# Attention block with a shared feed-forward and top-2 routed experts

A Trainium2 kernel in raw Bass, and a series of changes to it. Each change is traced through the code, then its result is given.

The kernel normalises 4096 tokens of width 256, runs attention, a shared feed-forward, and 43 routed expert tiles of 256, 128 or 64 rows, with matmuls on fp16 high and low parts. Routed tile j has step number R0 + j, with R0 = 8, and uses the buffers of its parity: weights `w_fc` and `w_pj`, biases `b_fc` and `b_pj`. The sync engine loads them, reading the tile's expert from `tab_e` and skipping loads where the expert equals that of tile j - 2. The tensor engine multiplies, the scalar engine applies `gelu`, the vector engine splits and evicts, and gpsimd scatters rows to `tokens_y`. Hand-written semaphores order all of it: `s_mm1` and `s_gelu` gain 4 per tile, `s_mm2` and `s_ev` gain 2, and each weight or bias load semaphore gains 16 per tile of its parity, counted by `nth`.

## The inputs

The reference program's inputs, by name, type and shape:

~~~text
L0_attn_q: float32 [8, 512, 256]
L0_attn_k: float32 [1, 1024, 256]
L0_attn_v: float32 [1, 1024, 256]
L0_attn_scale_factor: float32 [1]
L0_attn_dropout_p: float32 [1]
L0_ffn_Wfc_s: float32 [256, 1024]
L0_ffn_bfc_s: float32 [1024]
L0_ffn_Wproj_s: float32 [1024, 256]
L0_ffn_bproj_s: float32 [256]
L0_ffn_Wr: float32 [256, 8]
L0_ffn_Wfc: float32 [8, 256, 1024]
L0_ffn_bfc: float32 [8, 1024]
L0_ffn_Wproj: float32 [8, 1024, 256]
L0_ffn_bproj: float32 [8, 256]
~~~

## The kernel

This version passes the check below. Parts that the changes do not touch are left out, as marked.

~~~python
from contextlib import ExitStack, contextmanager
import concourse.bass as bass
from concourse import mybir
TOKENS, D = 4096, 256
BATCH, QLEN, KEYS = 8, 512, 1024
HID, EXPERTS, TOP = 1024, 8, 2
P = 128
TILE = 256
SUB = TILE // P
DC = D // P
HC = HID // P
BANKS = 4
SHARED = TOKENS // TILE
UNIT = 64
UNIT_SHIFT = 6
UNITS = (TOKENS * TOP + EXPERTS * (UNIT - 1)) // UNIT
HALVES, QUARTERS = EXPERTS, EXPERTS - 1
FULLS = (UNITS - 2 * HALVES - QUARTERS) // 4
SMALL = HALVES + QUARTERS
ROUTED = FULLS + SMALL
Q0, MIXED = 2 * HALVES, 2 * SMALL
KINDS = ((0, 0, FULLS, TILE), (1, FULLS, FULLS + HALVES, P), (2, FULLS + HALVES, ROUTED, UNIT))
CAP = TOKENS + P
SPARE = EXPERTS * CAP
QT = TOKENS // P
KC = KEYS // P
KH = KC // 2
WS = 256.0
EPS = 1e-5
ROW = 2 * D
ROWX = ROW + 4
QUADS = 4
QW = ROW // QUADS
NA = 8
R0 = NA
S3 = NA + ROUTED
GATHERS = 4
WARM = 31
X_LOADS = ((0, 1), (1, 1), (2, 2), (4, 4), (8, 4), (12, 4))
def size_of(j):
    if j % 2 == 0 or j >= MIXED:
        return TILE
    return P if j < Q0 else UNIT
def moe_attention_block(nc, q, k, v, wfc_s, bfc_s, wproj_s, bproj_s, wr, wfc, bfc, wproj, bproj, out):
    f32, f16 = mybir.dt.float32, mybir.dt.float16
    i32, u32 = mybir.dt.int32, mybir.dt.uint32
    ALU = mybir.AluOpType
    ACT = mybir.ActivationFunctionType
    AX = mybir.AxisListType.X
    ds = bass.ds
    x_rows = q.rearrange("b s d -> (b s) d")
    out_rows = out.rearrange("b s d -> (b s) d")
# ... lines 53 to 58 left out
    def dram(name, shape, dt):
        return nc.dram_tensor(name, shape, dt, kind="Internal").ap()
    slots_x = dram("slots_x", (SPARE + TILE, ROWX), f16)
    tokens_y = dram("tokens_y", (TOP * TOKENS + TOP, D), f32)
    bias_e = dram("bias_e", (EXPERTS, D + 1), f32)
    key_scale = dram("key_scale", (SHARED, SUB * D), f32)
    wpack = dram("wpack", (EXPERTS * P, 4 * 2048), f16)
    k_pass = dram("k_pass", (KEYS, ROW), f16)
    bfct_d = dram("bfct_d", (P, EXPERTS * HC), f32)
    ctx = ExitStack()
    with ctx:
        def sb(name, shape, dt):
            return ctx.enter_context(nc.sbuf_tensor(name, shape, dt))
        def sem(name):
            return ctx.enter_context(nc.semaphore(name))
        def sem2(name):
            return [sem(name + "_even"), sem(name + "_odd")]
        def sb2(name, shape, dt):
            return [sb(name + str(n), shape, dt) for n in range(2)]
        ident_h = sb("ident_h", [P, P], f16)
        ident_f = sb("ident_f", [P, P], f32)
# ... lines 80 to 115 left out
        w_shared = sb2("w_shared", [P, 4096], f16)
        b_rows = sb("b_rows", [EXPERTS * HC + HC, P], f32)
        b_t = sb("b_t", [P, EXPERTS * HC + HC], f32)
        b_fc = sb2("b_fc", [P, HC], f32)
        b_pj = sb2("b_pj", [P, D + 1], f32)
        tail = sb2("tail", [P, SUB, 2], f32)
        to_i = sb2("to_i", [P, SUB], i32)
        b_pj_s = b_pj[0][0:EXPERTS, 0:D]
        b_both = sb("b_both", [EXPERTS, D + 1], f32)
        h32 = sb("h32", [P, HC, TILE], f32)
        h_split = sb2("h_split", [P, 2, HC, TILE], f16)
        cnt = sb("cnt", [P, EXPERTS], f32)
        cnt_i = sb("cnt_i", [P, EXPERTS], i32)
# ... lines 129 to 147 left out
        step_r = sb("step_r", [1, ROUTED], f32)
        tab_e = sb("tab_e", [1, ROUTED], i32)
        tab_x = sb("tab_x", [1, ROUTED], i32)
        tab_pad = sb("tab_pad", [1, EXPERTS], i32)
# ... lines 152 to 166 left out
        k_quad = [t[:, :].bitcast(f16).rearrange("p (t n) -> p t n", n=QW) for t in prob]
        w_fc = w_split
        w_pj = [t[:, :].bitcast(f16) for t in w_stage]
        k_split = [t[:, :, :, :].rearrange("p h c n -> p (h c n)").rearrange("p (c n) -> p c n", c=KH) for t in p_t]
        stages = [t[:, :] for t in w_stage] + [y_rows[:, :, :, :].rearrange("p g k d -> p (g k d)"),
# ... lines 172 to 174 left out
        ps_h = ctx.enter_context(nc.psum_tensor("ps_h", [P, BANKS * 512], f32))
        ps_v = ctx.enter_context(nc.psum_tensor("ps_v", [P, 1024], f32))
        ps_t = ctx.enter_context(nc.psum_tensor("ps_t", [P, 1024], f32))
# ... lines 178 to 182 left out
        def lg_ps(bank):
            return bank[:, 0:SUB * 2 * EXPERTS]
        def rk_ps(bank):
            return bank[:, 32:32 + SUB * EXPERTS]
        cn_ps = side[0][:, 48:48 + EXPERTS]
        bt_ps = misc[:, 128:128 + EXPERTS * HC + HC]
        s_const = sem("s_const")
        s_bias_in = sem("s_bias_in")
# ... lines 191 to 201 left out
        s_xs_in = sem2("s_xs_in")
        s_wfc_in = sem2("s_wfc_in")
        s_bfc_in = sem2("s_bfc_in")
        s_wpj_in = sem2("s_wpj_in")
        s_bpjx_in = sem2("s_bpjx_in")
        s_kv_in = sem2("s_kv_in")
        s_sc_in = sem2("s_sc_in")
# ... lines 209 to 241 left out
        s_mm1 = sem("s_mm1")
        s_gelu = sem("s_gelu")
        s_hhi = sem("s_hhi")
        s_hlo = sem("s_hlo")
        s_mm2 = sem("s_mm2")
        s_ev = sem("s_ev")
        s_kv_hi = sem("s_kv_hi")
        s_kv_lo = sem("s_kv_lo")
# ... lines 250 to 267 left out
        LNA, RA, RB, TABLE = 5, 9, 6, 50
        CONSTS = 19
        COUNT_READ, PAD_ROWS = 5, 6
        def chain(eng, s, start):
            at = [start]
            def settle():
                wait_ge(eng, s, at[0])
            def link(ins, wait=False):
                ins.then_inc(s, 1)
                at[0] = at[0] + 1
                if wait:
                    settle()
            return link, settle
        def wait_ge(eng, s, value):
            eng.wait_ge(s, value)
            eng.nop(nofuse=True)
        @contextmanager
        def pairs(eng, first, end):
            with eng.Fori(0, (end - first) // 2) as m:
                yield eng.snap(m * 2 + first)
        def nth(n, par, each=16):
            return (n - par) * (each // 2) + each
        def rows(ap, first, n):
            return ap[ds(first, n), :].rearrange("(a p) d -> p a d", p=P)
        JOBS = 2 * EXPERTS
        SLOW = 10
        def scale_slot(n):
            return 2 * n if n < SLOW else 2 * SLOW + (n - SLOW) + (n - SLOW) // 3
        def hi_slot(n):
            return 2 * n + 1 if n < SLOW else scale_slot(n)
        def lo_slot(n, half):
            return 2 * n + 2 + half if n < SLOW else scale_slot(n) + 2
        LATE = list(range(NA * SUB, QT)) + list(range(NA * SUB))
        SUMS = (range(0, 5), range(5, 10), range(10, 15), range(15, 20), range(20, 24), range(24, 28), range(28, 32), ())
        def scattered(j, par, mixed):
            if mixed:
                return j * 24 + par * 8
            return j * 32 - 16 * SMALL
        def x_half(i, hl):
            return x_split[i % 3][:, :, 0:ROW].rearrange("p a (f h c) -> p h a f c", h=2, c=DC)[:, hl]
        def k_half(h, hl):
            return k_split[h].rearrange("p k (f h c) -> p h k f c", h=2, c=DC)[:, hl]
        def k_rowwise(h):
            return prob[h][:, :].rearrange("p (k c f) -> p k f c", k=KH, c=DC)
        def by_chunk(t):
            return t[:, :, :].rearrange("p a (c f) -> p a f c", c=DC)
        HH = HID // 2
        def half_cols(w, h, at=0):
            return w[:, at:at + DC * HID].rearrange("p (c n) -> p c n", c=DC)[:, :, h * HH:(h + 1) * HH]
        block = ctx.enter_context(nc.Block())
        @block.sync
        def _(sp):
            def load_x(n):
                first, count = X_LOADS[n]
                sp.dma_start(acc[:, first * SUB:(first + count) * SUB, :], rows(x_rows, first * TILE, count * TILE)
                             ).then_inc(s_x_in[n], 16)
            def load_job(n):
                if n == 0:
                    for c in range(DC):
                        wait_ge(sp, s_w0_lo[c], 1)
                elif n == 1:
                    wait_ge(sp, s_wlo, 2)
                elif n == 2:
                    wait_ge(sp, s_kv_lo, 3)
                elif n == 3:
                    wait_ge(sp, s_hlo, BANKS * NA)
                else:
                    wait_ge(sp, s_wlo, 2 * (n - 2))
                if n < EXPERTS:
                    src = wfc_rows[n * D:(n + 1) * D, :].rearrange("(c p) n -> p c n", p=P)
                else:
                    src = wproj_rows[(n - EXPERTS) * HID:(n - EXPERTS + 1) * HID, :].rearrange("(c p) n -> p c n", p=P)
                sp.dma_start(stages[n % 4].rearrange("p (c n) -> p c n", c=DC if n < EXPERTS else HC), src
                             ).then_inc(s_w_in[n % 4], 16)
            def store_job(n):
                wait_ge(sp, s_wlo, 2 * (n + 2))
                if n < EXPERTS:
                    dst = wpack[n * P:(n + 1) * P, 0:4096]
                else:
                    dst = wpack[(n - EXPERTS) * P:(n - EXPERTS + 1) * P, 4096:8192]
                sp.dma_start(dst, splits[n % 4]).then_inc(s_w_out[n % 4], 16)
            def store_row(i):
                par = i % 2
                wait_ge(sp, s_xn, 2 * i + 2)
                sp.dma_start(key_scale[i:i + 1, :], xn[par][0:1, :, :].rearrange("p a d -> p (a d)")
                             ).then_inc(s_row_out[par], 16)
            def load_scale(b):
                for par in range(2):
                    wait_ge(sp, s_row_out[par], 16 * (b + 1))
                if b >= 2:
                    wait_ge(sp, s_mul, 4 * (b - 1))
                src = key_scale[2 * b:2 * b + 2, :].rearrange("r n -> (r n)")
                sp.dma_start(scale_b[b % 2][:, :], src.partition_broadcast(P)).then_inc(s_sc_in[b % 2], 16)
            load_x(0)
            for h in range(2):
                sp.dma_start(half_cols(w_stage[0], h),
                             wfc_s[:, h * HH:(h + 1) * HH].rearrange("(c p) n -> p c n", p=P)).then_inc(s_w0_in[h], 16)
            sp.dma_start(wr32[:, :, :], wr.rearrange("(c p) e -> p c e", p=P)).then_inc(s_wr_in, 16)
            sp.dma_start(b_rows[0:EXPERTS * HC, :], bfc_rows).then_inc(s_bias_in, 16)
            sp.dma_start(b_rows[EXPERTS * HC:, :], bfc_s_rows).then_inc(s_bias_in, 16)
            load_x(1)
            sp.dma_start(w_stage[1][:, :].rearrange("p (c n) -> p c n", c=HC),
                         wproj_s.rearrange("(c p) n -> p c n", p=P)).then_inc(s_wproj_in, 16)
            sp.dma_start(b_pj_s[:, :], bproj_s.partition_broadcast(EXPERTS)).then_inc(s_bpj_in, 16)
            sp.dma_start(b_both[:, 0:D], bproj).then_inc(s_bpj_in, 16)
            load_x(2)
            wait_ge(sp, s_const, CONSTS)
            for a in range(SUB):
                sp.dma_start(rows(slots_x, SPARE + a * P, P), zeros[:, :, :]).then_inc(s_pad, 16)
            store_row(0)
            for n in range(2):
                sp.dma_start(prob[n][:, :].rearrange("p (c n) -> p c n", c=KH), rows(k_rows, n * KH * P, KH * P)
                             ).then_inc(s_kv_in[0], 16)
            load_job(0)
            wait_ge(sp, s_bt, 1)
            sp.dma_start(bfct_d, b_t[:, 0:EXPERTS * HC]).then_inc(s_bt_out, 16)
            wait_ge(sp, s_bias, 1)
            sp.dma_start(bias_e, b_both[:, :]).then_inc(s_bias_e, 16)
            load_x(3)
            store_row(1)
            for i in range(1, NA):
                if i == 1:
                    load_scale(0)
                if i == 2:
                    sp.dma_start(v_stage, rows(v_rows, 0, KEYS)).then_inc(s_kv_in[1], 16)
                if i == 3:
                    load_x(4)
                if i == 4:
                    load_scale(1)
                if i == 5:
                    load_x(5)
                if i in (3, 4):
                    h = i - 3
                    wait_ge(sp, s_kv_lo, h + 1)
                    sp.dma_start(rows(k_pass, h * KH * P, KH * P), k_split[h]).then_inc(s_k_out[h], 16)
                if i in (4, 5):
                    h = i - 4
                    wait_ge(sp, s_k_out[h], 16)
                    for qd in range(QUADS):
                        src = k_pass[h * KH * P:(h + 1) * KH * P, qd * QW:(qd + 1) * QW].rearrange("(b t) f -> t b f", t=32)
                        sp.dma_start(k_quad[h][qd * 32:(qd + 1) * 32, :, :], src).then_inc(s_k_in[h], 16)
                store_row(i + 1)
                if i == 1:
                    load_job(1)
                if i == 6:
                    load_job(2)
            def expert_of(j):
                return sp.value_load(tab_e[0:1, ds(j, 1)], min_val=0, max_val=EXPERTS - 1)
            held = [sp.alloc_register(f"held{n}") for n in range(2)]
            other = [sp.alloc_register(f"other{n}") for n in range(2)]
            row_at = [sp.alloc_register(f"row_at{n}") for n in range(2)]
            def load_fc(j, par, first=False):
                if not first:
                    wait_ge(sp, s_mm1, BANKS * (R0 + j - 1))
                e = expert_of(j)
                if not first:
                    sp.reg_alu(other[par], held[par], e, ALU.subtract)
                sp.reg_mov(held[par], e)
                def load():
                    sp.dma_start(w_fc[par][:, :], wpack[ds(e * P, P), 0:4096]).then_inc(s_wfc_in[par], 16)
                    if not first:
                        wait_ge(sp, s_gelu, BANKS * (R0 + j - 1))
                    sp.dma_start(b_fc[par][:, :], bfct_d[:, ds(e * HC, HC)]).then_inc(s_bfc_in[par], 16)
                if first:
                    load()
                else:
                    with sp.If(sp.snap(other[par]) != 0):
                        load()
                    with sp.Else():
                        sp.sem_inc(s_wfc_in[par], 16)
                        wait_ge(sp, s_gelu, BANKS * (R0 + j - 1))
                        sp.sem_inc(s_bfc_in[par], 16)
            def load_pj(j, par, first=False):
                if not first:
                    wait_ge(sp, s_mm2, 2 * (R0 + j - 1))
                else:
                    wait_ge(sp, s_bias_e, 16)
                e = sp.snap(held[par], min_val=0, max_val=EXPERTS - 1)
                def load():
                    sp.dma_start(w_pj[par][:, :], wpack[ds(e * P, P), 4096:8192]).then_inc(s_wpj_in[par], 16)
                    if not first:
                        wait_ge(sp, s_ev, 2 * (R0 + j - 1))
                    sp.dma_start(b_pj[par][:, :], bias_e[ds(e, 1), :].rearrange("e n -> (e n)").partition_broadcast(P)
                                 ).then_inc(s_bpjx_in[par], 16)
                if first:
                    load()
                else:
                    with sp.If(sp.snap(other[par]) != 0):
                        load()
                    with sp.Else():
                        sp.sem_inc(s_wpj_in[par], 16)
                        wait_ge(sp, s_ev, 2 * (R0 + j - 1))
                        sp.sem_inc(s_bpjx_in[par], 16)
            def load_slots(j, par, n, first=False):
                if not first:
                    wait_ge(sp, s_xt2, j - 1)
                r = sp.value_load(tab_x[0:1, ds(j, 1)], min_val=0, max_val=SPARE)
                sp.reg_mov(row_at[par], r)
                for qd in range(QUADS if first else QUADS // 2):
                    src = slots_x[ds(r, n), qd * QW:(qd + 1) * QW].rearrange("(b t) f -> t b f", t=32)
                    sp.dma_start(x_quad[par][qd * 32:(qd + 1) * 32, 0:n // 32, :], src).then_inc(s_xs_in[par], 16)
            def load_tail(j, par, n, first=False):
                if not first:
                    wait_ge(sp, s_to, j - 1)
                r = sp.snap(row_at[par], min_val=0, max_val=SPARE)
                p = min(n, P)
                sp.dma_start(tail[par][0:p, 0:n // p, :].bitcast(f16),
                             slots_x[ds(r, n), ROW:].rearrange("(a p) d -> p a d", p=p)).then_inc(s_tail[par], 16)
            for u in range(QT):
                k, phase = u // 3, u % 3
                i = NA + 1 + k
                if phase == 1 and i < SHARED:
                    store_row(i)
                if u == 0:
                    load_job(3)
                for n in range(JOBS):
                    if u == lo_slot(n, 1) + 1:
                        store_job(n)
                        if n + 4 < JOBS:
                            load_job(n + 4)
                if u % 4 == 2 and u // 4 + 2 < BATCH:
                    load_scale(u // 4 + 2)
                if u == 24:
                    wait_ge(sp, s_table, PAD_ROWS)
                    for e in range(EXPERTS):
                        first_pad = sp.value_load(tab_pad[0:1, e:e + 1], min_val=0, max_val=SPARE - P)
                        sp.dma_start(rows(slots_x, first_pad, P), zeros[:, :, :]).then_inc(s_pad, 16)
                    sp.dma_start(rows(slots_x, first_pad + P, P), zeros[:, :, :]).then_inc(s_pad, 16)
                if u == 27:
                    wait_ge(sp, s_table, TABLE)
                    wait_ge(sp, s_bt_out, 16)
                    for n in range(4):
                        wait_ge(sp, s_w_out[n], 16 * (EXPERTS // 4))
                    wait_ge(sp, s_w_out[0], 16 * (JOBS // 4))
                    load_fc(0, 0, first=True)
                    for par in range(2):
                        wait_ge(sp, s_scat[par], 32 * SHARED)
                    wait_ge(sp, s_pad, 16 * (EXPERTS + 1 + SUB))
# ... lines 506 to 514 left out
            def body2(j, par, slots=None, this=TILE):
                if j is not LAST:
                    load_fc(j + 1, 1 - par)
                load_tail(j, par, this, first=isinstance(j, int) and j == 1)
                if slots is not None:
                    load_slots(j + 2, par, slots)
                load_pj(j, par, first=isinstance(j, int) and j == 1)
            LAST = ROUTED - 1
            body2(1, 1, slots=P, this=P)
            body2(2, 0, slots=TILE)
            with pairs(sp, 3, Q0 - 1) as j:
                body2(j, 1, slots=P, this=P)
                body2(j + 1, 0, slots=TILE)
            body2(Q0 - 1, 1, slots=UNIT, this=P)
            body2(Q0, 0, slots=TILE)
            with pairs(sp, Q0 + 1, MIXED - 1) as j:
                body2(j, 1, slots=UNIT, this=UNIT)
                body2(j + 1, 0, slots=TILE)
            body2(MIXED - 1, 1, slots=TILE, this=UNIT)
            body2(MIXED, 0, slots=TILE)
            with pairs(sp, MIXED + 1, ROUTED - 2) as j:
                body2(j, 1, slots=TILE)
                body2(j + 1, 0, slots=TILE)
            body2(ROUTED - 2, 1)
            body2(LAST, 0)
            def load_y(p):
                u, n = LATE[p], p % GATHERS
                if p >= GATHERS:
                    wait_ge(sp, s_gated, 2 * (p - GATHERS) + 2)
                sp.dma_start(y_rows[:, n, :, :],
                             tokens_y[u * P * TOP:(u + 1) * P * TOP, :].rearrange("(p k) d -> p k d", k=TOP)
                             ).then_inc(s_gat[n], 16)
            def store_out(u):
                sp.dma_start(out_rows[u * P:(u + 1) * P, :], acc[:, u, :]).then_inc(s_out, 16)
# ... lines 549 to 551 left out
            for g in range(SHARED - NA):
# ... lines 553 to 558 left out
                for a in range(SUB):
                    u = (NA + g) * SUB + a
                    wait_ge(sp, s_gated, 2 * LATE.index(u) + 2)
                    wait_ge(sp, s_ev, 2 * (S3 + g) + a + 1)
                    store_out(u)
            wait_ge(sp, s_out, 16 * QT)
        @block.gpsimd
        def _(pool):
# ... lines 567 to 596 left out
            def inv_std(i):
                par = i % 2
                wait_ge(pool, s_lna, (i + 1) * LNA)
                g.tensor_tensor(rstd[par][:, :], var_eps[par][:, :], neg_half[:, :], ALU.pow).then_inc(s_rstd, 1)
            def split_w_lo(m, piece):
                src, dst = stages[(m - 2) % 4], splits[(m - 2) % 4]
                if piece == 0:
                    wait_ge(pool, s_whi, m)
                at = piece * 1024
                g.tensor_tensor(dst[:, 2048 + at:3072 + at], src[:, at:at + 1024], dst[:, at:at + 1024],
                                ALU.subtract).then_inc(s_wlo, 1)
            def scatter(i):
# ... lines 609 to 641 left out
            def scatter_y(j, par, n=TILE, mixed=False, first=False):
                wait_ge(pool, s_to, j + 1)
                wait_ge(pool, s_ev, 2 * (R0 + j) + 2)
                p = min(n, P)
                for a in range(n // p):
                    if not first or a:
                        wait_ge(pool, s_y_out, scattered(j, par, mixed) + 16 * a)
                    g.indirect_dma_start(tokens_y, bass.IndirectOffsetOnAxis(ap=to_i[par][0:p, a:a + 1], axis=0),
                                         y_sb[par][0:p, a, :], None).then_inc(s_y_out, 16)
            scatter_y(0, 0, mixed=True, first=True)
            scatter_y(1, 1, P, mixed=True)
            with pairs(pool, 2, Q0) as j:
                scatter_y(j, 0, mixed=True)
                scatter_y(j + 1, 1, P, mixed=True)
            with pairs(pool, Q0, MIXED) as j:
                scatter_y(j, 0, mixed=True)
                scatter_y(j + 1, 1, UNIT, mixed=True)
            with pairs(pool, MIXED, ROUTED - 1) as j:
                scatter_y(j, 0)
                scatter_y(j + 1, 1)
            scatter_y(ROUTED - 1, 0)
        @block.scalar
        def _(act):
            def scale_w(m):
                src = stages[(m - 2) % 4]
                act.wait_ge(s_w_in[(m - 2) % 4], 16 * ((m - 2) // 4 + 1))
                nc.scalar.mul(src, src, WS).then_inc(s_wsc, 1)
            def split_w_hi(m):
                n = m - 2
                src, dst = stages[n % 4], splits[n % 4]
                act.wait_ge(s_wsc, m - 1)
                if n in (2, 3):
                    act.wait_ge(s_mm2, 2 * NA)
                if n >= 4:
                    act.wait_ge(s_w_out[n % 4], 16 * (n // 4))
                nc.scalar.copy(dst[:, 0:2048], src).then_inc(s_whi, 1)
            def split_x_hi(i):
                par = i % 2
                if i >= 3:
                    act.wait_ge(s_scat[1 - par], 64 * ((i - 3) // 2 + 1))
                    act.wait_ge(s_tr, i - 2)
                act.wait_ge(s_xn, 2 * i + 2)
                nc.scalar.copy(x_half(i, 0), by_chunk(xn[par])).then_inc(s_hl, 1)
            def load_quads(j, par, n):
                act.wait_ge(s_xt2, j - 1)
                act.nop(nofuse=True)
                r = act.value_load(tab_x[0:1, ds(j, 1)], min_val=0, max_val=SPARE)
                for qd in range(QUADS // 2, QUADS):
                    src = slots_x[ds(r, n), qd * QW:(qd + 1) * QW].rearrange("(b t) f -> t b f", t=32)
                    act.dma_start(x_quad[par][qd * 32:(qd + 1) * 32, 0:n // 32, :], src).then_inc(s_xs_in[par], 16)
            def gelu(t, par, bias, first=False, n=TILE, banks=range(BANKS)):
                for b in banks:
                    act.wait_ge(s_mm1, BANKS * t + b + 1)
                    if not first:
                        act.wait_ge(s_hlo, BANKS * (t - 1) + b + 1)
                    for half in range(2):
                        hc = 2 * b + half
                        ins = nc.scalar.activation(h32[:, hc, 0:n], ps_h[:, hc * TILE:hc * TILE + n],
                                                   ACT.Gelu_apprx_tanh, bias=bias[:, hc:hc + 1], scale=1.0 / WS)
                    ins.then_inc(s_gelu, 1)
                    if b == 0 and not (isinstance(t, int) and t < 2):
                        act.wait_ge(s_mm2, 2 * (t - 1))
                    act.wait_ge(s_gelu, BANKS * t + b + 1)
                    nc.scalar.copy(h_split[par][:, 0, 2 * b:2 * b + 2, 0:n], h32[:, 2 * b:2 * b + 2, 0:n]).then_inc(s_hhi, 1)
            b_s = b_t[:, EXPERTS * HC:EXPERTS * HC + HC]
            act.wait_ge(s_const, CONSTS)
            nc.scalar.activation(gap_exp[:, 0:SUB], neg_half[:, :], ACT.Gelu_apprx_tanh).then_inc(s_warm, 1)
# ... lines 709 to 737 left out
            def exp(u):
                par = u % 2
                act.wait_ge(s_nm, u + 1)
                if u >= 2:
                    act.wait_ge(s_inv, u - 1)
                nc.scalar.activation(prob[par][:, :], prob[par][:, :], ACT.Exp, bias=neg_max[par][:, 0:1],
                                     accum_out=row_sum[par][:, 0:1]).then_inc(s_exp, 1)
            def p_hi(u):
                par = u % 2
                for kk in range(2):
                    act.wait_ge(s_pt, 2 * u + kk + 1)
                    if kk == 0 and u >= 2:
                        act.wait_ge(s_pv, u - 1)
                    nc.scalar.copy(p_t[par][:, 0, 4 * kk:4 * kk + 4, :],
                                   ps_t[:, kk * 512:(kk + 1) * 512].rearrange("p (c n) -> p c n", n=P)).then_inc(s_phi, 1)
            def step2(j, par, n=TILE, following=None):
                if following is not None:
                    load_quads(j + 2, par, following)
                act.wait_ge(s_bfc_in[par], nth(j, par))
                gelu(R0 + j, par, b_fc[par], n=n)
            exp(0)
            exp(1)
            for u in range(QT):
                p_hi(u)
                if u == 30:
                    act.wait_ge(s_bfc_in[0], 16)
                    act.wait_ge(s_wlo, 2 * (JOBS + 1))
                    act.wait_ge(s_w_out[2], 16 * (JOBS // 4))
                    gelu(R0, 0, b_fc[0], banks=(0, 1))
                if u % 3 == 1 and NA + 1 + u // 3 < SHARED:
                    split_x_hi(NA + 1 + u // 3)
# ... lines 769 to 775 left out
                if u == 24:
                    act.wait_ge(s_ra, RA * SHARED)
                    act.wait_ge(s_warm, 1)
                    nc.scalar.activation(gap_exp[:, :], gap_all[:, :], ACT.Exp, scale=1.0 / WS).then_inc(s_gexp, 1)
            gelu(R0, 0, b_fc[0], banks=(2, 3))
            load_quads(2, 0, TILE)
            act.wait_ge(s_w_out[3], 16 * (JOBS // 4))
            with pairs(act, 1, Q0 - 1) as j:
                step2(j, 1, P, following=P)
                step2(j + 1, 0, following=TILE)
            step2(Q0 - 1, 1, P, following=UNIT)
            step2(Q0, 0, following=TILE)
            with pairs(act, Q0 + 1, MIXED - 1) as j:
                step2(j, 1, UNIT, following=UNIT)
                step2(j + 1, 0, following=TILE)
            step2(MIXED - 1, 1, UNIT, following=TILE)
            step2(MIXED, 0, following=TILE)
            with pairs(act, MIXED + 1, ROUTED - 2) as j:
                step2(j, 1, following=TILE)
                step2(j + 1, 0, following=TILE)
# ... lines 796 to 801 left out
        def _(dve):
            ve = nc.vector
            def wait_x(i):
                for n, (first, count) in enumerate(X_LOADS):
                    if first == i:
                        dve.wait_ge(s_x_in[n], 16)
                        dve.nop(nofuse=True)
            def copy_xt(i, bank=tr16):
                dve.wait_ge(s_tr, i + 1)
                ve.tensor_copy(x_t[:, i, :, :], bank[:, :].rearrange("p (c n) -> p c n", n=TILE)).then_inc(s_xt, 1)
            def front_a(stat=None, route=None, bank=misc):
                if stat is not None:
                    i, par = stat, stat % 2
                    lna, lna_settle = chain(dve, s_lna, i * LNA)
                    wait_x(i)
                    lna(ve.bn_stats(stats[:, 0, :], acc[:, i * SUB, :]))
                if route is not None:
                    r, rpar = route, route % 2
                    ra, ra_settle = chain(dve, s_ra, r * RA)
                    dve.wait_ge(s_logit, r + 1)
                    ra(ve.tensor_reduce(logits[:, :, :], lg_ps(bank).rearrange("p (a h e) -> p a e h", a=SUB, h=2), AX, ALU.add))
                if stat is not None:
                    lna(ve.bn_stats(stats[:, 1, :], acc[:, i * SUB + 1, :]))
                if route is not None:
# ... lines 826 to 850 left out
            def normalize(i):
                par = i % 2
                dve.wait_ge(s_rstd, i + 1)
                if i >= 2:
                    dve.wait_ge(s_row_out[par], 16 * (i // 2))
                for a in range(SUB):
                    ve.tensor_scalar(xn[par][:, a, :], acc[:, i * SUB + a, :], mean_var[par][:, a, 0:1],
                                     rstd[par][:, a:a + 1], ALU.subtract, ALU.mult).then_inc(s_xn, 1)
            def split_x_lo(i):
                par = i % 2
                wait_ge(dve, s_hl, 2 * i - 1)
                ve.tensor_tensor(x_half(i, 1), by_chunk(xn[par]), x_half(i, 0), ALU.subtract).then_inc(s_hl, 1)
# ... lines 863 to 883 left out
            def front_b(norm=None, split=None, route=None, bank=misc):
                if norm is not None:
                    normalize(norm)
                if route is not None:
                    slots_first(route, bank)
                if split is not None:
                    split_x_lo(split)
                if route is not None:
                    slots_rest(route)
            def split_h(t, par, n=TILE, banks=range(BANKS)):
                for b in banks:
                    dve.wait_ge(s_hhi, BANKS * t + b + 1)
                    ve.tensor_tensor(h_split[par][:, 1, 2 * b:2 * b + 2, 0:n], h32[:, 2 * b:2 * b + 2, 0:n],
                                     h_split[par][:, 0, 2 * b:2 * b + 2, 0:n], ALU.subtract).then_inc(s_hlo, 1)
            def evict_shared(i, t, part=None):
                for a in range(SUB) if part is None else (part,):
                    u = i * SUB + a
                    dve.wait_ge(s_mm2, 2 * t + a + 1)
                    ve.scalar_tensor_tensor(out=acc[:, u, :], in0=ps_y[a][:, :], scalar=1.0 / WS,
                                            in1=acc[:, u, :], op0=ALU.mult, op1=ALU.add).then_inc(s_ev, 1)
            front_a(stat=0)
            normalize(0)
# ... lines 906 to 909 left out
            def split_w0_lo(h):
                dve.wait_ge(s_w0_hi[h], 1)
                ve.scalar_tensor_tensor(out=half_cols(w_shared[0], h, 2048), in0=half_cols(w_stage[0], h), scalar=WS,
                                        in1=half_cols(w_shared[0], h), op0=ALU.mult, op1=ALU.subtract
                                        ).then_inc(s_w0_lo[h], 1)
            def split_w1_lo(piece):
                dve.wait_ge(s_whi, 1)
                at = piece * 1024
                ve.scalar_tensor_tensor(out=w_shared[1][:, 2048 + at:3072 + at], in0=w_stage[1][:, at:at + 1024], scalar=WS,
                                        in1=w_shared[1][:, at:at + 1024], op0=ALU.mult, op1=ALU.subtract
                                        ).then_inc(s_wlo, 1)
# ... lines 921 to 937 left out
            def split_key_lo(h):
                dve.wait_ge(s_kv_hi, 1 + h)
                ve.tensor_tensor(k_half(h, 1), k_rowwise(h), k_half(h, 0), ALU.subtract).then_inc(s_kv_lo, 1)
            def split_value_lo():
                dve.wait_ge(s_kv_hi, 3)
                ve.tensor_tensor(v_split[:, 1, :, :], v_stage, v_split[:, 0, :, :], ALU.subtract).then_inc(s_kv_lo, 1)
            def turn_keys(m):
                h, at = m // 2, 8 * (m % 2)
                dve.wait_ge(s_k_in[h], 16 * QUADS)
                ve.transpose(k_t[:, :, m * TILE:(m + 1) * TILE].rearrange("p c (b t) -> p b c t", t=32),
                             k_quad[h][:, at:at + 8, :].rearrange("p b (r c) -> p b c r", r=32)).then_inc(s_k_t, 1)
# ... lines 949 to 994 left out
            def finish(u):
                par = u % 2
                dve.wait_ge(s_inv, u + 1)
                dve.wait_ge(s_pv, u + 1)
                ve.scalar_tensor_tensor(out=acc[:, u, :], in0=ps_y[par][:, :], scalar=inv_sum[par][:, 0:1],
                                        in1=acc[:, u, :], op0=ALU.mult, op1=ALU.add).then_inc(s_fin, 1)
# ... lines 1001 to 1009 left out
            def in_order(tab, src, top):
                turns = tab[:, 0:MIXED].rearrange("o (n k) -> o k n", k=2)
                link(ve.tensor_scalar(turns[:, 0, :], src[:, 0:SMALL], float(top), None, ALU.min))
                link(ve.tensor_scalar(turns[:, 1, :], src[:, FULLS:], float(top), None, ALU.min))
                link(ve.tensor_scalar(tab[:, MIXED:], src[:, SMALL:FULLS], float(top), None, ALU.min))
# ... lines 1015 to 1085 left out
            def turn_slots(j, par, n=TILE):
                dve.wait_ge(s_xs_in[par], nth(j, par, 16 * QUADS))
                if not (isinstance(j, int) and j < 2):
                    dve.wait_ge(s_mm1, BANKS * (R0 + j - 1))
                ve.transpose(x_t[:, par, :, 0:n].rearrange("p c (b t) -> p b c t", t=32),
                             x_quad[par][:, 0:n // 32, :].rearrange("p b (r c) -> p b c r", r=32)).then_inc(s_xt2, 1)
# ... lines 1092 to 1121 left out
            def evict(t, par, bias, subs=SUB, first=False):
                for a in range(subs):
                    dve.wait_ge(s_mm2, 2 * t + a + 3 - subs)
                    ve.scalar_tensor_tensor(out=y_sb[par][:, a, :], in0=ps_y[a][:, :], scalar=1.0 / WS,
                                            in1=bias[:, 0:D], op0=ALU.mult, op1=ALU.add).then_inc(s_ev, SUB // subs)
            def rows_of(j, par, n=TILE, mixed=False):
                p = min(n, P)
                dve.wait_ge(s_bpjx_in[par], nth(j, par))
                dve.wait_ge(s_tail[par], nth(j, par))
                if not (isinstance(j, int) and j < 2):
# ... lines 1132 to 1135 left out
            def evict2(j, par, n=TILE):
                evict(R0 + j, par, b_pj[par], SUB if n == TILE else 1, first=isinstance(j, int) and j < 2)
            def body2(j, par, prev=TILE, this=TILE, following=TILE, mixed=True):
                split_h(R0 + j, par, this, banks=(0, 1, 2))
                rows_of(j - 1, 1 - par, prev, mixed)
                turn_slots(j + 1, 1 - par, n=following)
                split_h(R0 + j, par, this, banks=(3,))
                evict2(j - 1, 1 - par, prev)
# ... lines 1144 to 1175 left out
            for i in range(NA, SHARED):
# ... lines 1177 to 1180 left out
                else:
                    if i > NA + 1:
                        dve.wait_ge(s_gated, TOP * SUMS[i - NA - 1][0])
                    evict_shared(i - 1, t - 1)
                    dve.wait_ge(s_ev, 2 * t)
                    for p in SUMS[i - NA - 1]:
                        add_routed(p)
# ... lines 1188 to 1190 left out
        def _(pe):
            mm = nc.tensor.matmul
            TERMS = ((0, 0), (0, 1), (1, 0))
# ... lines 1194 to 1202 left out
            def tr1(i):
                pe.wait_ge(s_hl, 2 * i)
                if i:
                    pe.wait_ge(s_xt, i)
                transpose_quads(x_split[i % 3]).then_inc(s_tr, 1)
            def tr1_side(i, u):
                pe.wait_ge(s_hl, 2 * i)
                pe.wait_ge(s_fin, u - 1)
                transpose_quads(x_split[i % 3], out=side16[u % 2]).then_inc(s_tr, 1)
# ... lines 1212 to 1232 left out
            def count_all(i):
                pe.wait_ge(s_ra, (i + 1) * RA)
                pe.wait_ge(s_rb, (i - 1) * RB + 3)
                mm(cn_ps, ones_h[:, :], mask_sum[:, :], start=True, stop=False)
                for a in range(SUB):
                    ins = mm(cn_ps, ones_h[:, :], mask[i % 2][:, a, :], start=False, stop=a == SUB - 1)
                ins.then_inc(s_count, 1)
            def up_banks(t, x, w, banks, cols=TILE):
                wv = w[:, :].rearrange("p (h c n) -> p h c n", h=2, c=DC)
                for b in banks:
                    if isinstance(t, int) and t == R0:
                        pe.wait_ge(s_mul, QT - 1 + b // 2)
                    elif not (isinstance(t, int) and t == 0):
                        pe.wait_ge(s_gelu, BANKS * (t - 1) + b + 1)
                    for hc in (2 * b, 2 * b + 1):
                        n = 0
# ... lines 1249 to 1253 left out
                    ins.then_inc(s_mm1, 1)
            def up_shared(i, t, banks=range(BANKS)):
                pe.wait_ge(s_xt, i + 1)
                up_banks(t, x_t[:, i, :, :], w_shared[0], banks)
            def down(t, par, w, subs=range(SUB), each=1):
                pe.wait_ge(s_hlo, BANKS * (t + 1))
                wv = w[:, :].rearrange("p (h c n) -> p h c n", h=2, c=HC)
                for a in subs:
                    if isinstance(t, int) and t == R0:
                        pe.wait_ge(s_fin, QT - 1 + a)
                    elif not (isinstance(t, int) and t == 0):
                        pe.wait_ge(s_ev, 2 * (t - 1) + a + 1)
                    n = 0
                    for wl, xl in TERMS:
# ... lines 1268 to 1282 left out
            def keep_busy(count):
                for n in range(count):
                    mm(ps_v[:, 0:P], ident_h[:, :], ident_h[:, :], start=True, stop=True)
# ... lines 1286 to 1312 left out
            def down_first(a, terms):
                wv = w_shared[1][:, :].rearrange("p (h c n) -> p h c n", h=2, c=HC)
                pe.wait_ge(s_hlo, BANKS)
                for n in terms:
                    wl, xl = TERMS[n]
# ... lines 1318 to 1339 left out
            def scores(u):
# ... lines 1341 to 1344 left out
                else:
                    pe.wait_ge(s_k_t, KC // 2)
                    pe.wait_ge(s_gelu, BANKS * (NA - 1) + 2 * par + 2)
                for half in range(2):
                    n = 0
# ... lines 1350 to 1378 left out
            def side_work(u):
# ... lines 1380 to 1382 left out
                if phase < 2 and i - 1 < SHARED:
                    if u < 2:
                        pe.wait_ge(s_ev, 2 * NA)
                    else:
                        pe.wait_ge(s_fin, u - 1)
# ... lines 1388 to 1395 left out
            def values(u):
                par = u % 2
                if u < 2:
                    pe.wait_ge(s_kv_lo, 3)
                    pe.wait_ge(s_ev, 2 * NA)
                else:
                    pe.wait_ge(s_fin, u - 1)
# ... lines 1403 to 1411 left out
                ins.then_inc(s_pv, 1)
            def up2(j, par, n=TILE, banks=range(BANKS)):
                pe.wait_ge(s_xt2, j + 1)
                pe.wait_ge(s_wfc_in[par], nth(j, par))
                up_banks(R0 + j, x_t[:, par, :, :], w_fc[par], banks, cols=n)
            def down2(j, par, n=TILE):
                pe.wait_ge(s_wpj_in[par], nth(j, par))
                if n == TILE:
                    down(R0 + j, par, w_pj[par])
                else:
                    down(R0 + j, par, w_pj[par], subs=(0,), each=SUB)
# ... lines 1423 to 1435 left out
            def body2(j, par, prev=TILE, this=TILE):
                up2(j, par, this)
                down2(j - 1, 1 - par, prev)
# ... lines 1439 to 1456 left out
_INS = ["L0_attn_q", "L0_attn_k", "L0_attn_v", "L0_ffn_Wfc_s", "L0_ffn_bfc_s", "L0_ffn_Wproj_s", "L0_ffn_bproj_s",
        "L0_ffn_Wr", "L0_ffn_Wfc", "L0_ffn_bfc", "L0_ffn_Wproj", "L0_ffn_bproj"]
_OUTS = [((8, 512, 256), "float32")]
def kernel(**inputs):
# ... lines 1461 to 1466 left out
    for name in _INS:
        a = _np.ascontiguousarray(inputs[name])
        arrays[f"in_{name}_dram"] = a
        args.append(nc.dram_tensor(f"in_{name}_dram", a.shape, _mybir.dt.from_np(a.dtype), kind="ExternalInput").ap())
    for n, (shape, dtype) in enumerate(_OUTS):
        dt = _mybir.dt.from_np(_np.dtype(dtype))
        args.append(nc.dram_tensor(f"out_{n}_dram", shape, dt, kind="ExternalOutput").ap())
# ... lines 1474 to 1477 left out
~~~

## The check

Each version is built for the chip and then run in the instruction-level simulator with its race detector on. The run must end, and the outputs must be finite and agree with the reference within bounds. A version can fail by a data race (a PSUM bank conflict among them), a semaphore race, a deadlock, NaN or inf, wrong values, a read of memory that it has not written, or a refusal by the build. The simulator fills memory that was never written with NaN and refuses most reads of bytes that still belong to an earlier tile.

## Change 1, to the kernel above

This one passes the check and is taken as given; a later change starts from it.

~~~diff
--- before.py
+++ after.py
@@ -416,6 +416,18 @@
             held = [sp.alloc_register(f"held{n}") for n in range(2)]
             other = [sp.alloc_register(f"other{n}") for n in range(2)]
             row_at = [sp.alloc_register(f"row_at{n}") for n in range(2)]
+            def expert_of(j):
+                return sp.value_load(tab_e[0:1, ds(j, 1)], min_val=0, max_val=EXPERTS - 1)
+            def load_weights(j_par, e, dst, first_col, loaded, always):
+                def load():
+                    sp.dma_start(dst[:, :], wpack[ds(e * P, P), first_col:first_col + 4096]).then_inc(loaded, 16)
+                if always:
+                    load()
+                else:
+                    with sp.If(sp.snap(other[j_par]) != 0):
+                        load()
+                    with sp.Else():
+                        sp.sem_inc(loaded, 16)
             def load_fc(j, par, first=False):
                 if not first:
                     wait_ge(sp, s_mm1, BANKS * (R0 + j - 1))
~~~

## Change 2, on top of change 1

~~~diff
--- before.py
+++ after.py
@@ -435,41 +435,21 @@
                 if not first:
                     sp.reg_alu(other[par], held[par], e, ALU.subtract)
                 sp.reg_mov(held[par], e)
-                def load():
-                    sp.dma_start(w_fc[par][:, :], wpack[ds(e * P, P), 0:4096]).then_inc(s_wfc_in[par], 16)
-                    if not first:
-                        wait_ge(sp, s_gelu, BANKS * (R0 + j - 1))
-                    sp.dma_start(b_fc[par][:, :], bfct_d[:, ds(e * HC, HC)]).then_inc(s_bfc_in[par], 16)
-                if first:
-                    load()
-                else:
-                    with sp.If(sp.snap(other[par]) != 0):
-                        load()
-                    with sp.Else():
-                        sp.sem_inc(s_wfc_in[par], 16)
-                        wait_ge(sp, s_gelu, BANKS * (R0 + j - 1))
-                        sp.sem_inc(s_bfc_in[par], 16)
+                load_weights(par, e, w_fc[par], 0, s_wfc_in[par], first)
+                if not first:
+                    wait_ge(sp, s_gelu, BANKS * (R0 + j - 1))
+                sp.dma_start(b_fc[par][:, :], bfct_d[:, ds(e * HC, HC)]).then_inc(s_bfc_in[par], 16)
             def load_pj(j, par, first=False):
                 if not first:
                     wait_ge(sp, s_mm2, 2 * (R0 + j - 1))
-                else:
+                e = sp.snap(held[par], min_val=0, max_val=EXPERTS - 1)
+                load_weights(par, e, w_pj[par], 4096, s_wpj_in[par], first)
+                if not first:
+                    wait_ge(sp, s_ev, 2 * (R0 + j - 1))
+                if first:
                     wait_ge(sp, s_bias_e, 16)
-                e = sp.snap(held[par], min_val=0, max_val=EXPERTS - 1)
-                def load():
-                    sp.dma_start(w_pj[par][:, :], wpack[ds(e * P, P), 4096:8192]).then_inc(s_wpj_in[par], 16)
-                    if not first:
-                        wait_ge(sp, s_ev, 2 * (R0 + j - 1))
-                    sp.dma_start(b_pj[par][:, :], bias_e[ds(e, 1), :].rearrange("e n -> (e n)").partition_broadcast(P)
-                                 ).then_inc(s_bpjx_in[par], 16)
-                if first:
-                    load()
-                else:
-                    with sp.If(sp.snap(other[par]) != 0):
-                        load()
-                    with sp.Else():
-                        sp.sem_inc(s_wpj_in[par], 16)
-                        wait_ge(sp, s_ev, 2 * (R0 + j - 1))
-                        sp.sem_inc(s_bpjx_in[par], 16)
+                sp.dma_start(b_pj[par][:, :], bias_e[ds(e, 1), :].rearrange("e n -> (e n)").partition_broadcast(P)
+                             ).then_inc(s_bpjx_in[par], 16)
             def load_slots(j, par, n, first=False):
                 if not first:
                     wait_ge(sp, s_xt2, j - 1)
~~~

The change moves the conditional weight loads of `load_fc` and `load_pj` into `load_weights` and issues the `b_fc` and `b_pj` loads for every tile, outside the branch. Two things are to be checked: whether each overwrite of `b_fc[par]` and `b_pj[par]` follows every read of its previous contents, and whether `e` still holds the tile's expert after the `If`/`Else`.

`b_fc[par]` was last read by `gelu` of tile j - 2, which adds 1 to `s_gelu` per bank. Its fourth bank brings the count to 4 * (R0 + j - 1), 36 for j = 2, and `wait_ge(sp, s_gelu, BANKS * (R0 + j - 1))` stands before the new DMA. The scalar engine passed its `s_bfc_in[par]` wait before those activations, so the next 16 cannot meet it. `evict` reads `b_pj[par]` as `bias[:, 0:D]`; tile j - 2 ends at `s_ev` = 2 * (R0 + j - 1), the value awaited. `rows_of` for that tile stands ahead of its eviction on the vector queue, which is strict FIFO by the Trainium skill's PSUM page. The first `b_pj` load still waits for `s_bias_e`. Every overwrite follows its readers.

In `load_fc`, `e` comes from `value_load`; in `load_pj`, from `sp.snap(held[par])`. The two arms hold one `dma_start` and one `sem_inc`, and neither reassigns `e` or `held[par]`. `held[par]` is next written by `load_fc(j + 2, par)`, called in `body2(j + 1)`, after `load_pj(j, par)`. Both bias addresses name the tile's expert.

Verdict: it passes the check.

Result: the version passed the check.

## Change 3, to the kernel above

This one passes the check and is taken as given; a later change starts from it.

~~~diff
--- before.py
+++ after.py
@@ -416,6 +416,15 @@
             held = [sp.alloc_register(f"held{n}") for n in range(2)]
             other = [sp.alloc_register(f"other{n}") for n in range(2)]
             row_at = [sp.alloc_register(f"row_at{n}") for n in range(2)]
+            def load_changed(par, loads, sems, first):
+                if first:
+                    loads()
+                else:
+                    with sp.If(sp.snap(other[par]) != 0):
+                        loads()
+                    with sp.Else():
+                        for s in sems:
+                            sp.sem_inc(s, 16)
             def load_fc(j, par, first=False):
                 if not first:
                     wait_ge(sp, s_mm1, BANKS * (R0 + j - 1))
~~~

## Change 4, on top of change 3

~~~diff
--- before.py
+++ after.py
@@ -432,41 +432,25 @@
                 if not first:
                     sp.reg_alu(other[par], held[par], e, ALU.subtract)
                 sp.reg_mov(held[par], e)
-                def load():
+                def loads():
                     sp.dma_start(w_fc[par][:, :], wpack[ds(e * P, P), 0:4096]).then_inc(s_wfc_in[par], 16)
                     if not first:
                         wait_ge(sp, s_gelu, BANKS * (R0 + j - 1))
                     sp.dma_start(b_fc[par][:, :], bfct_d[:, ds(e * HC, HC)]).then_inc(s_bfc_in[par], 16)
-                if first:
-                    load()
-                else:
-                    with sp.If(sp.snap(other[par]) != 0):
-                        load()
-                    with sp.Else():
-                        sp.sem_inc(s_wfc_in[par], 16)
-                        wait_ge(sp, s_gelu, BANKS * (R0 + j - 1))
-                        sp.sem_inc(s_bfc_in[par], 16)
+                load_changed(par, loads, (s_wfc_in[par], s_bfc_in[par]), first)
             def load_pj(j, par, first=False):
                 if not first:
                     wait_ge(sp, s_mm2, 2 * (R0 + j - 1))
                 else:
                     wait_ge(sp, s_bias_e, 16)
                 e = sp.snap(held[par], min_val=0, max_val=EXPERTS - 1)
-                def load():
+                def loads():
                     sp.dma_start(w_pj[par][:, :], wpack[ds(e * P, P), 4096:8192]).then_inc(s_wpj_in[par], 16)
                     if not first:
                         wait_ge(sp, s_ev, 2 * (R0 + j - 1))
                     sp.dma_start(b_pj[par][:, :], bias_e[ds(e, 1), :].rearrange("e n -> (e n)").partition_broadcast(P)
                                  ).then_inc(s_bpjx_in[par], 16)
-                if first:
-                    load()
-                else:
-                    with sp.If(sp.snap(other[par]) != 0):
-                        load()
-                    with sp.Else():
-                        sp.sem_inc(s_wpj_in[par], 16)
-                        wait_ge(sp, s_ev, 2 * (R0 + j - 1))
-                        sp.sem_inc(s_bpjx_in[par], 16)
+                load_changed(par, loads, (s_wpj_in[par], s_bpjx_in[par]), first)
             def load_slots(j, par, n, first=False):
                 if not first:
                     wait_ge(sp, s_xt2, j - 1)
~~~

The change has `load_fc` and `load_pj` call `load_changed`, whose `Else` increments both semaphores in succession with no wait on `s_gelu` or `s_ev` between. Two things are to be checked: whether an `Else` increment of `s_bfc_in[par]` cannot satisfy the scalar engine's wait for an earlier `b_fc[par]` load, and whether one of `s_bpjx_in[par]` cannot satisfy an earlier wait in `rows_of`.

`load_fc(j, par)` first waits for `s_mm1` at 4 * (R0 + j - 1), which tile j - 2's four matmul banks reach. Those banks wait in `up2` and `up_banks` for `s_xt2`, `s_wfc_in[par]` and `s_gelu` of tile j - 3. The scalar engine meets `act.wait_ge(s_bfc_in[par], nth(j, par))` for tile j - 2 only after tile j - 3's last copy and a `load_quads`. So the tensor engine can finish tile j - 2 while that wait is still ahead. If the expert is unchanged, the `Else` then adds 16 to `s_bfc_in[par]` at once. For odd tiles 5 and 7, the wait for `nth(5, 1)` = 48 can be met by tile 5's own load or by tile 7's increment. That is a semaphore race, and on a chip `gelu` could read `b_fc[par]` before its DMA lands.

`s_bpjx_in[par]` does not share the fault. Ahead of `load_pj(j, par)` in the same sync `body2`, `load_slots(j + 2, par, slots)` waits for `s_xt2` at j + 1, which `turn_slots(j, par)` reaches, and the vector engine's `body2` issues that after `rows_of(j - 2)` and its wait. The last two tiles pass no `slots` and rest on the `s_to` wait in `load_tail`, whose increments are not printed.

Verdict: it fails with a semaphore race.

Result: the version failed with a semaphore race.

~~~text
SemaphoreRace: Activation (I-11914) waits for semaphore $131 s_bfc_in_odd >= 48, which can be met by SP (I-940) (incremented it to 48) and also by SP (I-943) (incremented it to 64): on hardware the wait may pass after either.
~~~

## Change 5, to the kernel above

~~~diff
--- before.py
+++ after.py
@@ -411,11 +411,21 @@
                     load_job(1)
                 if i == 6:
                     load_job(2)
-            def expert_of(j):
-                return sp.value_load(tab_e[0:1, ds(j, 1)], min_val=0, max_val=EXPERTS - 1)
             held = [sp.alloc_register(f"held{n}") for n in range(2)]
             other = [sp.alloc_register(f"other{n}") for n in range(2)]
             row_at = [sp.alloc_register(f"row_at{n}") for n in range(2)]
+            def expert_of(j):
+                return sp.value_load(tab_e[0:1, ds(j, 1)], min_val=0, max_val=EXPERTS - 1)
+            def load_weights(j_par, e, dst, first_col, loaded, always):
+                def load():
+                    sp.dma_start(dst[:, :], wpack[ds(e * P, P), first_col:first_col + 4096]).then_inc(loaded, 16)
+                if always:
+                    load()
+                else:
+                    with sp.If(sp.snap(other[j_par]) != 0):
+                        load()
+                    with sp.Else():
+                        sp.sem_inc(loaded, 16)
             def load_fc(j, par, first=False):
                 if not first:
                     wait_ge(sp, s_mm1, BANKS * (R0 + j - 1))
@@ -423,20 +433,10 @@
                 if not first:
                     sp.reg_alu(other[par], held[par], e, ALU.subtract)
                 sp.reg_mov(held[par], e)
-                def load():
-                    sp.dma_start(w_fc[par][:, :], wpack[ds(e * P, P), 0:4096]).then_inc(s_wfc_in[par], 16)
-                    if not first:
-                        wait_ge(sp, s_gelu, BANKS * (R0 + j - 1))
-                    sp.dma_start(b_fc[par][:, :], bfct_d[:, ds(e * HC, HC)]).then_inc(s_bfc_in[par], 16)
-                if first:
-                    load()
-                else:
-                    with sp.If(sp.snap(other[par]) != 0):
-                        load()
-                    with sp.Else():
-                        sp.sem_inc(s_wfc_in[par], 16)
-                        wait_ge(sp, s_gelu, BANKS * (R0 + j - 1))
-                        sp.sem_inc(s_bfc_in[par], 16)
+                load_weights(par, e, w_fc[par], 0, s_wfc_in[par], first)
+                if not first:
+                    wait_ge(sp, s_gelu, BANKS * (R0 + j - 1))
+                sp.dma_start(b_fc[par][:, :], bfct_d[:, ds(e * HC, HC)]).then_inc(s_bfc_in[par], 16)
             def load_pj(j, par, first=False):
                 if not first:
                     wait_ge(sp, s_mm2, 2 * (R0 + j - 1))
~~~

The change makes `load_fc` load weights through `load_weights` and load `b_fc` for every tile outside the branch, while `load_pj` keeps its own branch. Two things are to be checked: whether the wait on `s_gelu` puts each `b_fc[par]` overwrite after the last `gelu` that reads its old contents, and whether `s_wfc_in[par]` and `s_bfc_in[par]` each gain 16 per tile on both paths.

`gelu` reads `bias[:, hc:hc + 1]` for eight values of `hc`, two per bank, and attaches its `s_gelu` increment to the second activation of each bank. Tile j - 2, the previous user of `b_fc[par]`, ends at 4 * (R0 + j - 1). `load_fc` waits for exactly that count between `load_weights` and the `b_fc[par]` DMA; for j = 2 it is 36, being 32 from the eight shared steps and 4 from tile 0. The scalar queue is strict FIFO by the Trainium skill's PSUM page, so each overwrite, even with the same expert's bias, follows the last read.

`load_weights` adds 16 to `s_wfc_in[par]` by its DMA in one arm and by `sp.sem_inc(loaded, 16)` in the other. Both stand behind the `s_mm1` wait, after the tensor engine has passed tile j - 2's wait in `up2`. `s_bfc_in[par]` gets 16 from one DMA outside the branch, behind the `s_gelu` wait, so tile j - 2's wait on the scalar engine is also past. Both counts follow `nth(j, par)`. `load_pj` keeps its branch, and `other[par]` and `held[par]` are set as it reads them.

Verdict: it passes the check.

Result: the version passed the check.
